# Two attention layers, then a top-two mixture-of-experts feed-forward layer

A Trainium2 kernel in raw Bass, and a series of changes to it. Each change is traced through the code, then its result is given.

The kernel runs eight attention units, four batches in each of two layers, as a software pipeline over `STEPS`: a step projects one unit, takes score maxima for a second, exponentials for a third and weighted sums for a fourth. Products form in the PSUM tensors `SC`, `MX`, `PV` and `PR`; the scalar and vector engines evacuate them, mostly as pairs of fp16 high and low halves, and Pool takes part of the low halves and the normalisation. Normalised token rows are scattered by expert into `zbuf`, tiles of 256 rows pass through `hidden`, `gelu` and `output`, and results return through `ybuf` to be mixed. The bias `b2` enters each 128-row half of an expert tile as one matmul of `pick` with `B2`, whose rows 0 to 7 hold high halves and rows 32 to 39 low halves. Every order between engines comes from explicit counting semaphores.

## The inputs

The reference program's inputs, by name, type and shape:

~~~text
x: float32 [4, 128, 32, 32]
L0_conv_theta_w: float32 [64, 128]
L0_conv_phi_w: float32 [64, 128]
L0_conv_proj_w: float32 [128, 128]
L1_attn_Wk: float32 [128, 128]
L1_attn_bk: float32 [128]
L1_attn_Wq: float32 [128, 128]
L1_attn_bq: float32 [128]
L1_attn_Wv: float32 [128, 128]
L1_attn_bv: float32 [128]
L1_ffn_Wg: float32 [128, 8]
L1_ffn_bg: float32 [8]
L1_ffn_W1: float32 [8, 128, 512]
L1_ffn_b1: float32 [8, 512]
L1_ffn_W2: float32 [8, 512, 128]
L1_ffn_b2: float32 [8, 128]
~~~

## The kernel

This version passes the check below. Parts that the changes do not touch are left out, as marked.

~~~python
import math
from contextlib import ExitStack
import concourse.bass as bass
from concourse import mybir
F32 = mybir.dt.float32
F16 = mybir.dt.float16
BF16 = mybir.dt.bfloat16
I32 = mybir.dt.int32
U32 = mybir.dt.uint32
ALU = mybir.AluOpType
ACT = mybir.ActivationFunctionType
AX = mybir.AxisListType
P = 128
B = 4
S = 1024
T = S // P
TT = B * T
PAIRS = T // 2
UNITS = 2 * B
CE = 64
SCALE = [CE ** -0.5, P ** -0.5]
EPS = 1e-5
WS = 64.0
HALF = 512
VW = P + 1
CST = 128.0
RK = 0.5 ** (1.0 / 3.0)
TOP = 2.0 ** 15
E = 8
HID = 512
HC = HID // P
TR = 2 * P
CAP = TT * P + TR
CT = CAP // TR
MT = TT * P // TR
FIRST = 8
SECOND = 8
REST = TT * P * 2 // TR + E - FIRST - SECOND
NT = TT * P * 2 // TR + E - 1
EARLY = (B - 1) * S * 2 // TR + E - 1
ROW = 2 * P + 4
PADS = E + E
IN_BUFS = 8
Y_BUFS = 20
def build(nc, x, theta_w, phi_w, proj_w, Wk, bk, Wq, bq, Wv, bv, Wg, bg, W1, b1, W2, b2, out):
    ds = bass.ds
    with ExitStack() as ctx:
        def sb(name, shape, dt):
            return ctx.enter_context(nc.sbuf_tensor(name, shape, dt))
        def ps(name, shape, dt=F32):
            return ctx.enter_context(nc.psum_tensor(name, shape, dt))
        def sem(name):
            return ctx.enter_context(nc.semaphore(name))
        X = sb("X", [P, B, S], F32)
        X16 = sb("X16", [P, 2, S], F16)
        X16h, X16l = (X16[:, j] for j in range(2))
        TOK = sb("TOK", [P, TT, P], F32)
        ZZ = sb("ZZ", [P, TT, ROW], F16)
        ZN = ZZ[:, :, 2 * P:ROW].bitcast(I32)
        QK = sb("QK", [P, 3, 4, S], F16)
        QH, QL, KH, KL = (QK[:, :, j, :] for j in range(4))
        VH = sb("VH", [P, 4, T, VW], F16)
        VL = sb("VL", [P, 4, T, P], F16)
        EH = sb("EH", [P, 2, T, S], F16)
        EL = sb("EL", [P, 2, T, S], F16)
        E32 = sb("E32", [P, 2, S], F32)
        mx = sb("mx", [P, T], F32)
        mx16 = sb("mx16", [P, 2, PAIRS], F16)
        ident16 = sb("ident16", [P, P], F16)
        ident32 = sb("ident32", [P, P], F32)
        ones16 = sb("ones16", [P, P], F16)
        B2 = sb("B2", [P, P], F16)
        B232 = sb("B232", [P, P], F32)
        pick = sb("pick", [P, E, P], F16)
        W32 = sb("W32", [P, 5, P], F32)
        W16 = sb("W16", [P, 2, 3, 2, P], F16)
        W0b = sb("W0b", [P, 3, P], F32)
        WT32 = sb("WT32", [P, 2, P], F32)
        nvec = sb("nvec", [P, 1], F32)
        svec = sb("svec", [P, 2], F32)
        rec = sb("rec", [P, 1], F32)
        stats = sb("stats", [P, 2, 6], F32)
        mv = sb("mv", [P, 2, T, 2], F32)
        lnc = sb("lnc", [P, 2], F32)
        lnv = sb("lnv", [P, 2], F32)
        r0 = sb("r0", [P, 2], F32)
# ... lines 87 to 89 left out
        ZC = sb("ZC", [P, 2, P], F32)
        Z = sb("Z", [P, 2, P], F32)
# ... lines 92 to 95 left out
        LG = sb("LG", [P, 2, T, E], F32)
# ... lines 97 to 116 left out
        WT = sb("WT", [P, 2, TT], F32)
# ... lines 118 to 133 left out
        scratch = W32[:].rearrange("p a b -> p (a b)")
        past_at = scratch[:, 0:REST * 2 * E]
        over = scratch[:, REST * 2 * E:REST * 2 * E + E * MT].rearrange("p (e n) -> p e n", e=E)
        jump_at = W0b[:].rearrange("p a b -> p (a b)")
        tabf = sb("tabf", [P, 2, FIRST + SECOND + REST], F32)
        tabi = sb("tabi", [P, 2, FIRST + SECOND + REST], I32)
        padrow = sb("padrow", [P, E], I32)
        ones16f = sb("ones16f", [P, 2 * E], F32)
        W1H = sb("W1H", [P, E * HID], F16)
        W1L = sb("W1L", [P, E * HID], F16)
        W2HL = EL0.rearrange("p (g k d) -> p g k d", g=E * HC, k=2)
        W10b = [t[:].bitcast(F32) for t in (W1H, W1L)]
        Xw = X[:].rearrange("p a b -> p (a b)")
        Xg = Xw.rearrange("p (g d) -> p g d", g=E * HC)
        tin = EH0[:, 0:IN_BUFS * 2 * ROW].rearrange("p (b q r) -> p b q r", q=2, r=ROW)
        zT = EH1[:, 0:4 * TR].rearrange("p (b h r) -> p b h r", b=2, h=2)
        hh, hl = (EH1[:, at:at + 2 * HC * TR].rearrange("p (b r) -> p b r", b=2)
                  for at in (4 * TR, 4 * TR + 2 * HC * TR))
        h32 = E32
        y32 = QK[:].rearrange("p a b c -> p (a b c)").bitcast(F32)[:, 0:Y_BUFS * TR] \
            .rearrange("p (b q c) -> p b q c", b=Y_BUFS, q=2)
        yid = sb("yid", [P, Y_BUFS, 2], U32)
        VL0 = VL[:].rearrange("p a t c -> p (a t c)")
        half = EL1.shape[1] // 2
        yin = [t.bitcast(F32).rearrange("p (t s c) -> p t s c", t=T, s=2)
               for t in (EL1[:, 0:half], EL1[:, half:], VL0, EH0[:, half:])]
        zbuf = nc.dram_tensor("zbuf", [E * CAP + E * TR, ROW], F16, kind="Internal").ap()
        ybuf = nc.dram_tensor("ybuf", [2 * TT * P + PADS * TR, P], F32, kind="Internal").ap()
        SC = ps("SC", [P, 2, HALF])
        MX = ps("MX", [P, S])
        PV = ps("PV", [P, 2, HALF])
        PR = ps("PR", [P, 2, HALF])
        GR = PV[:, 1, 0:3 * P]
        WIDE = [t[:].rearrange("p b n -> p (b n)") for t in (SC, PV)]
# ... lines 168 to 230 left out
        zt_full = sem("zt_full")
        zt_ready = sem("zt_ready")
        h_full = sem("h_full")
        h_ready = sem("h_ready")
        hh_ready = sem("hh_ready")
        hl_ready = sem("hl_ready")
        y_full = sem("y_full")
        yid_ready = sem("yid_ready")
        y_ready = sem("y_ready")
        b2_zeroed = sem("b2_zeroed")
        b2_high = sem("b2_high")
        b2_ready = sem("b2_ready")
        pick_zero = sem("pick_zero")
        picks_made = sem("picks_made")
        y_out = [sem(f"y_out{b}") for b in range(Y_BUFS)]
        y_in = [sem(f"y_in{k}") for k in range(2 * B)]
        mixed = sem("mixed")
        summed = sem("summed")
        o_full = sem("o_full")
        o_ready = sem("o_ready")
        STEPS = range(-2, UNITS + 2)
        def pair_before(s):
            return (s - 2, PAIRS - 1) if s > 1 else None
        def roles(s):
            return (s if 0 <= s < UNITS else None, s - 1 if 0 <= s - 1 < UNITS else None,
                    s + 1 if 0 <= s + 1 < UNITS else None, s + 2 if s + 2 < UNITS + B else None)
        USES = [{"values": (0, 0), "queries": (1, 0), "keys": (2, 0)},
# ... lines 258 to 260 left out
        def uses(v):
            return USES[0 if v < 3 else 1 if v < B else 2 if v < UNITS else 3]
        def per_pair(v, bank):
            return sum(h == bank for h, _ in uses(v).values())
        def whole(v):
            return v is not None and v >= UNITS + 2
        def uses_before(v, bank):
            return (sum(PAIRS * per_pair(w, bank) for w in range(min(v, UNITS + 2)))
                    + (max(0, v - UNITS - 2) if bank == 1 else 0))
        def used(v, name, i):
            bank, k = uses(v)[name]
            return i * per_pair(v, bank) + (uses_before(v, bank) + k)
        def plain(v, bank):
            return 1 if v >= B and bank == 0 else 0
        def highs(v, name, i):
            bank, k = uses(v)[name]
            before = sum(PAIRS * (per_pair(w, bank) - plain(w, bank)) for w in range(min(v, UNITS + 2)))
            return i * (per_pair(v, bank) - plain(v, bank)) + (before + k - plain(v, bank))
        def product(v, name, width=256):
            bank, _ = uses(v)[name]
            return bank, (PR[:, bank, 0:width] if bank < 2 else PV[:, 0, 0:width])
        def rows_product():
            return PR[:, 0, :]
        def rows_half(h):
            return MX[:, h * HALF:(h + 1) * HALF].bitcast(F16)
        def rank_sums(c):
            return MX[:, HALF:HALF + 2 * E * T] if c == 0 else SC[:, 1, 0:2 * E * T]
        def mx_base(s):
            return sum((1 if t + 2 < B else 0) + (T if 0 <= t + 1 < UNITS else 0) + (2 if whole(t + 2) else 0)
                       for t in range(-2, s))
        def mx_pairs(s):
            return mx_base(s) + (1 if s + 2 < B else 0)
        def first_half(g, p):
            return g * 4 + (p - 1)
        def second_half(g, p):
            if isinstance(g, int) and g == PAIRS * UNITS - 1:
                return g * 4 + p + 3
            return g * 4 + (p + 5)
        def late_pair(u, a, i):
            if isinstance(i, int) and i == 0:
                return None if a is None else (a, PAIRS - 1)
            return None if u is None else (u, i - 1)
        def expert_registers(engine, name, n):
            return [engine.alloc_register(f"{name}{b}") for b in range(n)]
        def load_experts(engine, registers, j):
            n = len(registers)
            engine.load(registers, tabi[0:1, 1, ds(j, n)])
        def expert(engine, registers, b):
            return engine.snap(registers[b], min_val=0, max_val=E - 1)
        block = ctx.enter_context(nc.Block())
        @block.sync
        def _(sp):
# ... lines 313 to 323 left out
            for j, bias in enumerate((bq, bk, bv)):
                sp.dma_start(W32[0:1, 2 + j, :], bias).then_inc(b_in, 16)
            sp.wait_ge(g_in, 16 * 2)
            sp.dma_start(Wg32[0:1, :], bg).then_inc(g_in, 16)
            for e in range(E):
                sp.dma_start(W10b[e // PAIRS][:, e % PAIRS * HID:(e % PAIRS + 1) * HID],
                             W1[e, 0, :].partition_broadcast(P)).then_inc(w1_in, 16)
            sp.wait_ge(iotas, 7)
            unused = zbuf[E * CAP:, :].rearrange("(n q p) r -> n p q r", q=2, p=P)
            for n in range(E):
                sp.dma_start(unused[n, :, :, 0:2 * P], zer[:]).then_inc(pad_static, 16)
                sp.dma_start(unused[n, :, :, 2 * P:ROW], padid[:, E + n].bitcast(F16)).then_inc(pad_static, 16)
            for r in (0, 32):
                sp.dma_start(B232[r:r + E, :], b2).then_inc(b2_in, 16)
            def row(m, h):
                sp.wait_ge(mx_scaled, 2 * m + h + 1)
                for t in range(PAIRS):
                    c = h * HALF + t * P
                    sp.dma_start(QL[0:1, m % 3, c:c + P], mx16[:, h, t:t + 1]).then_inc(row_in[h], 16)
            for m in range(UNITS):
                row(m, 0)
                if m == 2:
                    sp.wait_ge(x_lo, B)
                    sp.wait_ge(mx_full, mx_base(1) + 1)
                    sp.dma_start(Xw.rearrange("p (e h) -> p e h", e=E), W1.rearrange("e d h -> d e h")).then_inc(w1_in, 16)
                row(m, 1)
# ... lines 350 to 355 left out
            def pads():
                sp.wait_ge(pad_ready, 1)
                for e in range(E):
                    r = sp.value_load(padrow[0:1, e:e + 1], min_val=e * CAP, max_val=e * CAP + TT * P)
                    pad = zbuf[ds(r, TR), :].rearrange("(q p) r -> p q r", q=2)
                    sp.dma_start(pad[:, :, 0:2 * P], zer[:]).then_inc(pad_done, 16)
                    sp.dma_start(pad[:, :, 2 * P:ROW], padid[:, e].bitcast(F16)).then_inc(pad_done, 16)
            def load_tile(j):
                b = j % IN_BUFS
# ... lines 365 to 369 left out
            H = T // 2
            def load_outputs(k):
                y_rows = ybuf[S * k:S * (k + 1), :].rearrange("(t p s) c -> p t s c", p=P, s=2)
                sp.dma_start(yin[k // 2][:, k % 2 * H:(k % 2 + 1) * H], y_rows).then_inc(y_in[k], 16)
            def store(k):
                sp.wait_ge(o_ready, k + 1)
                c = slice(k % 2 * HALF, (k % 2 + 1) * HALF)
                sp.dma_start(out[k // 2][:, c], X[:, k // 2, c]).then_inc(out_done, 16)
            def written(tiles_):
                for b in range(Y_BUFS):
                    n = len(range(b, tiles_, Y_BUFS))
                    if n:
                        sp.wait_ge(y_out[b], 32 * n)
# ... lines 383 to 408 left out
        def _(pool):
            nc.gpsimd.memset(ident32[:], 0.0).then_inc(zero_ready, 1)
            pool.wait_ge(zero_ready, 1)
            nc.gpsimd.affine_select(out=ident32[:], in_=ident32[:], compare_op=ALU.not_equal, fill=1.0, base=0,
                                    pattern=[[-1, P]], channel_multiplier=1).then_inc(zero_ready, 1)
            pool.wait_ge(zero_ready, 2)
            nc.gpsimd.tensor_copy(ident16[:], ident32[:]).then_inc(const_ready, 1)
            iot = nc.gpsimd.iota
            iot(ZN[:, :, 0], [[2 * P, TT]], base=0, channel_multiplier=2).then_inc(iotas, 1)
            nc.gpsimd.memset(padid[:, :, :, 1], 2 * E).then_inc(iotas, 1)
            iot(padid[:, :, :, 0], [[TR, PADS], [P, 2]], base=2 * TT * P - 1, channel_multiplier=1) \
                .then_inc(iotas, 1)
            nc.gpsimd.memset(zer[:], 0.0).then_inc(iotas, 1)
            kw = dict(channel_multiplier=0, allow_small_or_imprecise_dtypes=True)
            iot(iota_e[:], [[1, E], [0, T]], base=0, **kw).then_inc(iotas, 1)
# ... lines 424 to 427 left out
            iot(start[:], [[CAP, E]], base=0, **kw).then_inc(iotas, 1)
            nc.gpsimd.memset(restart[:], 1.0).then_inc(iotas, 1)
            nc.gpsimd.memset(ones16f[:], 1.0).then_inc(iotas, 1)
            nc.gpsimd.memset(tri[:], 1.0).then_inc(tri_zero, 1)
            pool.wait_ge(tri_zero, 1)
            pool.wait_ge(iotas, 12)
            nc.gpsimd.affine_select(out=tri[:], in_=tri[:], compare_op=ALU.is_gt, fill=0.0, base=0,
                                    pattern=[[1, P]], channel_multiplier=-1).then_inc(iotas, 1)
            nc.gpsimd.memset(restart[:, :, 0:1], 0.0).then_inc(iotas, 1)
            nc.gpsimd.memset(QK[0:CE, :, 1, :], 0.0).then_inc(preset, 1)
            nc.gpsimd.memset(QK[0:CE, :, 3, :], 0.0).then_inc(preset, 1)
            pool.wait_ge(preset, 2)
            nc.gpsimd.memset(QK[0:1, :, 3, :], TOP).then_inc(preset, 1)
            nc.gpsimd.memset(ZZ[:, :, 0:1], CST).then_inc(preset, 1)
            nc.gpsimd.memset(ZZ[:, :, P:P + 1], 0.0).then_inc(preset, 1)
            nc.gpsimd.memset(pick[:], 0.0).then_inc(pick_zero, 1)
            pool.wait_ge(pick_zero, 1)
            for r in (0, 32):
                k = slice(r, r + E)
                nc.gpsimd.tensor_copy(pick[k], ident32[k, k].unsqueeze(2).to_broadcast([E, E, P])) \
                    .then_inc(picks_made, 1)
                pool.wait_ge(picks_made, r // 32 + 1)
            def scatter(t):
                for q in range(2):
                    nc.gpsimd.indirect_dma_start(
                        out=zbuf, out_offset=bass.IndirectOffsetOnAxis(ap=posi[:, q, t:t + 1], axis=0),
                        in_=ZZ[:, t, :], in_offset=None).then_inc(scattered[t // T], 16)
            for s in STEPS:
                u, a, _, _ = roles(s)
                before = pair_before(s)
                if s >= UNITS or (u is None and a is None and before is None):
                    continue
                def normalise(a_, i):
                    n = i + (PAIRS * a_ + 1)
                    t = ds(i * 2 + T * (a_ % B), 2)
                    k = ds(i * 2, 2)
                    def wide(r, first=0):
                        return r.unsqueeze(2).to_broadcast([P, 2, P - first])
                    pool.wait_ge(mv_ready, 2 * i + (T * a_ + 2))
                    nc.gpsimd.tensor_tensor(ZC[:], TOK[:, t, :], wide(mv[:, a_ % 2, k, 0]), ALU.subtract) \
                        .then_inc(zc_ready, 1)
                    pool.wait_ge(zc_ready, n)
                    pool.wait_ge(newton, i * 3 + (3 * PAIRS * a_ + 3))
                    nc.gpsimd.tensor_tensor(ZZ[:, t, 1:P], ZC[:, :, 1:P], wide(rstd[:, a_ % 2, k], 1), ALU.mult)
                    nc.gpsimd.tensor_tensor(Z[:, :, 1:P], ZC[:, :, 1:P], wide(rstd[:, a_ % 2, k], 1), ALU.mult).then_inc(zh_ready, 1)
                def split_last(i):
                    pool.wait_ge(z_ready, i + 1)
                    t = T * (a % B) + 2 * i
                    nc.gpsimd.tensor_tensor(ZZ[:, t:t + 2, P + 1:2 * P], (Z, ZC)[i % 2][:, :, 1:P], ZZ[:, t:t + 2, 1:P],
                                            ALU.subtract).then_inc(z_split, 1)
                def split(a_, i):
                    pool.wait_ge(zh_ready, i + (PAIRS * a_ + 1))
                    t = ds(i * 2 + T * (a_ % B), 2)
                    nc.gpsimd.tensor_tensor(ZZ[:, t, P + 1:2 * P], Z[:, :, 1:P], ZZ[:, t, 1:P], ALU.subtract) \
                        .then_inc(z_split, 1)
                def e_low(w, i):
                    pool.wait_ge(sc_free, second_half(i + PAIRS * w, 1) + 2)
                    c = slice(HALF, S)
                    nc.gpsimd.tensor_tensor(EL[:, w % 2, ds(i * 2, 2), c], E32h[1], EH[:, w % 2, ds(i * 2, 2), c],
                                            ALU.subtract).then_inc(e32_free[1], 1)
# ... lines 488 to 494 left out
                if s < UNITS - 1:
                    def low_weights(i):
                        pool.wait_ge(wexp_scaled, i + 1)
                        c = ds(i * S, S)
                        nc.gpsimd.tensor_tensor(W1L[:, c], Xw[:, c], W1H[:, c], ALU.subtract).then_inc(wexp_lo, 1)
                    if s == 3:
                        pool.wait_ge(w1_in, 16 * (2 + E))
                        for t in W10b:
                            nc.gpsimd.memset(t[0:1, :], 0.0).then_inc(w1_zeroed, 1)
                        pool.wait_ge(w1_zeroed, 2)
                    def expert_rows(i):
                        c = slice(i * S, (i + 1) * S)
                        nc.gpsimd.tensor_tensor(Xw[:, c], Xw[:, c], W10b[i // 2][:, i % 2 * S:(i % 2 + 1) * S],
                                                ALU.subtract).then_inc(w1_augmented, 1)
# ... lines 509 to 522 left out
                else:
                    pair(0, before)
                    for i in range(1, PAIRS):
                        split_last(i - 1)
                        pair(i, None)
                        if i == 2:
                            pool.wait_ge(rows_ready, 1)
                        if i >= 2:
                            scatter(2 * i - 4)
                            scatter(2 * i - 3)
            for t in range(2 * PAIRS - 4, TT):
                if t % T == 0:
                    pool.wait_ge(rows_ready, t // T + 1)
                scatter(t)
            def put(j):
                b = j % Y_BUFS
                pool.wait_ge(y_ready, j + 1)
                for q in range(2):
                    nc.gpsimd.indirect_dma_start(
# ... lines 542 to 546 left out
        def _(pe):
            def mm(o, w, r, start, stop):
                return nc.tensor.matmul(o, w, r, start=start, stop=stop)
            pe.wait_ge(const_ready, 2)
            pe.wait_ge(w_in, 16 * 3)
            nc.tensor.transpose(SC[:, 0, 0:P], W32[:, 0, :], ident32[:])
            nc.tensor.transpose(SC[:, 0, P:2 * P], W32[:, 1, :], ident32[:]).then_inc(wt_full, 1)
            for s in STEPS:
                u, a, m, v = roles(s)
                n_mx = mx_pairs(s)
                def residual_stream():
                    pe.wait_ge(x_in[v], 16)
                    pe.wait_ge(mx_free, n_mx)
                    for t in range(T):
                        last = nc.tensor.transpose(MX[:, t * P:(t + 1) * P], X[:, v, t * P:(t + 1) * P], ident32[:])
                    last.then_inc(mx_full, 1)
# ... lines 563 to 576 left out
                def stream():
                    return (KH[:, v % 3], KL[:, v % 3]) if lay else (X16h, X16l)
# ... lines 579 to 633 left out
                def router(o_, c):
                    mm(o_, X16h[:, c], WG16[:, 0, :], True, False)
                    mm(o_, X16l[:, c], WG16[:, 0, :], False, False)
                    return mm(o_, X16h[:, c], WG16[:, 1, :], False, True)
# ... lines 638 to 644 left out
                def rank(c):
# ... lines 646 to 652 left out
                    mm(rank_sums(c)[:, 0:E * T], tri[:], flat, True, True)
                    mm(rank_sums(c)[:, E * T:], ones16[:, 0:P], flat, True, True).then_inc(rank_full, 1)
                def rows_whole():
                    for h in range(2):
# ... lines 657 to 745 left out
                if s == 0:
                    pe.wait_ge(augmented, 1)
                    nc.tensor.transpose(GR[:, 0:P], W32[:, 2, :], ident32[:])
                    nc.tensor.transpose(GR[:, P:2 * P], W32[:, 3, :], ident32[:]).then_inc(aug_full, 1)
                pair(1, False, second=True)
                if s == 0:
                    pe.wait_ge(aug_copied, 1)
                    mm(GR[:, 2 * P:3 * P], WT32[:, 0, :], WT32[:, 1, :], True, True).then_inc(gram_full, 1)
                with pe.Fori(2, PAIRS) as i:
                    pair(i, False, rest=True)
            FT = [PR[:, h, :].bitcast(F16) for h in range(2)]
# ... lines 757 to 771 left out
                    o_ = WIDE[b % 2][:, c * TR:(c + 1) * TR]
                    w = ds(e * HID + c * P, P)
                    mm(o_, W1H[:, w], zT[:, b % 2, 0, :], True, False)
                    mm(o_, W1H[:, w], zT[:, b % 2, 1, :], False, False)
                    last = mm(o_, W1L[:, w], zT[:, b % 2, 0, :], False, True)
                last.then_inc(h_full, 1)
            def output(j, b, first, carried_over=False):
                pe.wait_ge(hl_ready, j + 1)
                if not first:
                    pe.wait_ge(y_ready, j - 1)
                e = expert(pe, last_experts if carried_over else tile_expert, b % 2 if carried_over else b)
                both = [W2HL[:, ds(e * HC + c, 1), :, :] for c in range(HC)]
                mine = pick[:, ds(e, 1), :]
                for q in range(2):
                    o_ = MX[:, (b % 2) * HALF + q * TR:(b % 2) * HALF + (q + 1) * TR]
                    for c in range(HC):
                        k = slice(c * TR + q * P, c * TR + (q + 1) * P)
                        if c < HC - 1:
                            mm(o_, hh[:, b % 2, k], both[c], c == 0, False)
                            mm(o_[:, 0:P], hl[:, b % 2, k], both[c][:, :, 0, :], False, False)
                        else:
                            mm(o_[:, 0:P], hl[:, b % 2, k], both[c][:, :, 0, :], False, False)
                            mm(o_[:, 0:P], mine, B2[:], False, False)
                            last = mm(o_, hh[:, b % 2, k], both[c], False, True)
                last.then_inc(y_full, 1)
            pe.wait_ge(table_ready, 2)
            pe.wait_ge(wexp_lo, 2 * PAIRS)
            pe.wait_ge(egap_ready, B)
            pe.wait_ge(b2_ready, 1)
            pe.wait_ge(picks_made, 2)
            tile_expert = expert_registers(pe, "pe_expert", IN_BUFS)
            last_experts = expert_registers(pe, "pe_last_expert", 2)
            load_experts(pe, tile_expert, 0)
            rows_T(None, 0, 16)
            rows_T(None, 1, 16)
            hidden(0, 0, True)
            rows_T(2, 2, 16)
            hidden(1, 1, True)
            rows_T(3, 3, 16)
            R = IN_BUFS
            for j in range(2, R):
                hidden(j, j, False)
# ... lines 814 to 848 left out
        def _(act):
            def cp(o, i_, scale=1.0):
                return nc.scalar.activation(o, i_, ACT.Copy, scale=scale)
            nc.scalar.preload_act_table_set("natural_log_exp_and_others")
            act.wait_ge(wt_full, 1)
            for j in range(2):
                for h in range(2):
                    cp(W16[:, 0, j, 0, CE * h:CE * h + CE], SC[:, 0, CE * j:CE * j + CE], WS)
            cp(W16[:, 0, 2, 0, :], SC[:, 0, P:2 * P], WS).then_inc(w_hi, 1)
            def later_weights():
                act.wait_ge(aug_full, 1)
                cp(WT32[:].rearrange("p a b -> p (a b)"), GR[:, 0:2 * P]).then_inc(aug_copied, 1)
                cp(W16[:, 1, 2, 0, :], W32[:, 4, :], WS)
                cp(WG16[:, 0, :], Wg32[:], WS).then_inc(w_hi, 1)
                act.wait_ge(b2_in, 32)
                act.wait_ge(b2_zeroed, 1)
                for r in (0, 32):
                    cp(B2[r:r + E, :], B232[r:r + E, :], WS).then_inc(b2_high, 1)
            def gram_high():
                act.wait_ge(gram_full, 1)
                cp(W16[:, 1, 0, 0, :], GR[:, 2 * P:3 * P], WS).then_inc(w_hi, 1)
            for s in STEPS:
                u, a, m, v = roles(s)
                n_mx = mx_pairs(s)
                def high_x():
                    if v > 0:
                        for h in range(3):
                            act.wait_ge(pr_full[h], uses_before(v, h))
                    act.wait_ge(x_in[v], 16)
                    cp(X16h[:], X[:, v, :]).then_inc(x_hi, 1)
                def residual_stream():
                    act.wait_ge(mx_full, n_mx)
                    cp(TOK[:, T * v:T * v + T, :], MX[:]).then_inc(mx_free, 1)
                if s == 4:
                    act.wait_ge(w1_augmented, PAIRS)
                def first_weights(i):
                    c = ds(i * S, S)
                    cp(W1H[:, c], Xw[:, c], svec[:, 1:2])
                    cp(Xw[:, c], Xw[:, c], svec[:, 1:2]).then_inc(wexp_scaled, 1)
                def transposed(i):
                    bank, product_ = product(v, "rows")
                    act.wait_ge(pr_full[bank], used(v, "rows", i) + 1)
                    o = X16 if v >= UNITS else QK[:, v % 3, 2:4, :]
                    cp(o[:, :, ds(i * 256, 256)], rows_product().rearrange("p (h c) -> p h c", h=2)) \
                        .then_inc(pr_free[bank], 1)
                def values(i):
                    bank, product_ = product(v, "values")
                    act.wait_ge(pr_full[bank], used(v, "values", i) + 1)
                    cp(VH[:, v % 4, ds(i * 2, 2), 0:P], product_, 1 / WS).then_inc(pr_high[bank], 1)
                def projected(name, i):
                    bank, product_ = product(v, name)
                    act.wait_ge(pr_full[bank], used(v, name, i) + 1)
                    c = ds(i * 256, 256)
                    if name == "queries":
                        cp(QH[:, v % 3, c], product_, 1 / WS).then_inc(pr_high[bank], 1)
                    else:
                        cp(KH[0:CE, v % 3, c], product_[0:CE, :], 1 / WS)
                        cp(KL[CE:P, v % 3, c], product_[CE:P, :], 1 / WS).then_inc(pr_high[bank], 1)
                def exponentials(x, i, p, h):
                    g = i + PAIRS * x
                    sc = SCALE[0 if x < B else 1]
                    c = slice(h * HALF, (h + 1) * HALF)
                    if h == 0:
                        act.wait_ge(sc_full, p + 1 if x == 0 and isinstance(i, int) and i == 0 else first_half(g, p))
                    else:
                        act.wait_ge(sc_full, second_half(g, p))
                    if p == 0:
                        act.wait_ge(e32_free[h], g + 1)
                    nc.scalar.activation(E32h[h][:, p, :], SC[:, p, :], ACT.Exp, scale=sc)
                    nc.scalar.activation(EH[:, x % 2, ds(i * 2 + p, 1), c], SC[:, p, :], ACT.Exp, scale=sc) \
                        .then_inc(sc_free, 1)
                def rstds(a_, i):
                    k = i + (PAIRS * a_ + 1)
                    act.wait_ge(mv_ready, 2 * i + (T * a_ + 2))
                    nc.scalar.activation(lnv[:], mv[:, a_ % 2, ds(i * 2, 2), 1], ACT.Ln, bias=lnc[:, 0:1]) \
                        .then_inc(ln_ready, 1)
                    act.wait_ge(ln_ready, k)
                    nc.scalar.activation(r0[:], lnv[:], ACT.Exp, bias=lnc[:, 1:2], scale=-0.5).then_inc(r0_ready, 1)
                def pair(i, before, first=False):
                    late = late_pair(u, a, i)
# ... lines 929 to 952 left out
                def gaps(c):
                    act.wait_ge(gap_ready, c + 1)
                    nc.scalar.activation(egap[:], gap[:], ACT.Exp).then_inc(egap_ready, 1)
                def normalise(a_, i):
                    n = PAIRS * (a_ - UNITS + 2) + i
                    act.wait_ge(shifted, n + 1)
                    act.wait_ge(z_split, PAIRS * a_ + i + (1 if n == 0 else 0))
                    for q in range(2):
                        k = 2 * i + q
# ... lines 962 to 966 left out
                def turned():
                    for h in range(2):
                        act.wait_ge(mx_full, n_mx + h + 1)
                        c = slice(h * HALF, (h + 1) * HALF)
                        cp(X16[:, :, c], rows_half(h).rearrange("p (k c) -> p k c", k=2)).then_inc(mx_free, 1)
                def second_weights():
                    act.wait_ge(wexp_in, 16)
                    for i in range(PAIRS):
                        g = slice(i * T, (i + 1) * T)
                        cp(W2HL[:, g, 0, :], Xg[:, g, :], WS).then_inc(wexp_scaled, 1)
                if s == UNITS - 1:
                    pair(0, before, True)
# ... lines 979 to 1014 left out
            nc.scalar.preload_act_table_set("gelu_and_others")
            act.wait_ge(table_ready, 2)
            def gelu(j):
                b = j % 2
                act.wait_ge(h_full, j + 1)
                if j >= 2:
                    act.wait_ge(hl_ready, j - 1)
                nc.scalar.activation(h32[:, b, :], WIDE[b], ACT.Gelu, scale=1 / WS).then_inc(h_ready, 1)
                act.wait_ge(h_ready, j + 1)
                if j >= 2:
                    act.wait_ge(y_full, j - 1)
                cp(hh[:, b, :], h32[:, b, :]).then_inc(hh_ready, 1)
            for j in range(NT):
                gelu(j)
            for k in range(2 * B):
                act.wait_ge(o_full, k + 1)
                c = slice(k % 2 * HALF, (k % 2 + 1) * HALF)
                cp(X[:, k // 2, c], WIDE[k // 2 % 2][:, c]).then_inc(o_ready, 1)
        @block.vector
        def _(dve):
            nc.vector.memset(nvec[:], -1.0)
            nc.vector.memset(svec[:, 0:1], 1.0)
            nc.vector.memset(svec[:, 1:2], WS).then_inc(vecs, 1)
            nc.vector.memset(ones16[:], 1.0).then_inc(const_ready, 1)
            nc.vector.memset(B2[:], 0.0).then_inc(b2_zeroed, 1)
            dve.wait_ge(vecs, 1)
            nc.vector.memset(nvec[0:1, :], 0.0)
            nc.vector.memset(svec[0:1, 0:1], 1.0 / CST)
            nc.vector.memset(svec[0:1, 1:2], WS / CST).then_inc(vecs, 1)
            nc.vector.memset(VH[:, :, :, P:VW], 1.0)
            nc.vector.memset(done[:], 0.0)
# ... lines 1046 to 1072 left out
                dve.wait_ge(vecs, 3)
                nc.vector.tensor_scalar(Wg32[:], Wg32[:], svec[:, 0:1], None, ALU.mult)
                nc.vector.tensor_scalar(W32[:, 2:5, :], W32[:, 2:5, :], svec[:, 0:1], None, ALU.mult) \
                    .then_inc(augmented, 1)
            def later_weights():
                dve.wait_ge(w_hi, 3)
                for o, i_ in ((W16[:, 1, 0, :, :], GR[:, 2 * P:3 * P]), (W16[:, 1, 2, :, :], W32[:, 4, :])):
                    nc.vector.scalar_tensor_tensor(out=o[:, 1, :], in0=i_, scalar=WS, in1=o[:, 0, :], op0=ALU.mult,
                                                   op1=ALU.subtract).then_inc(w_ready, 1)
                nc.vector.scalar_tensor_tensor(out=WG16[:, 1, :], in0=Wg32[:], scalar=WS, in1=WG16[:, 0, :],
                                               op0=ALU.mult, op1=ALU.subtract).then_inc(w_ready, 1)
                dve.wait_ge(b2_high, 2)
                r = slice(32, 32 + E)
                nc.vector.scalar_tensor_tensor(out=B2[r, :], in0=B232[r, :], scalar=WS, in1=B2[r, :], op0=ALU.mult,
                                               op1=ALU.subtract).then_inc(b2_ready, 1)
            dve.wait_ge(const_ready, 2)
            dve.wait_ge(iotas, 14)
            links = 0
            def link(instruction):
                nonlocal links
                links += 1
                instruction.then_inc(chain, 1)
                dve.wait_ge(chain, links)
            def tops(c):
                lg = LG[:, c % 2]
# ... lines 1098 to 1114 left out
            def weigh(c):
                dve.wait_ge(egap_ready, c + 1)
                link(nc.vector.tensor_scalar(den[:], egap[:], 1.0, WS, ALU.add, ALU.mult))
                w = WT[:, :, T * c:T * c + T]
                link(nc.vector.reciprocal(w[:, 0, :], den[:]))
                link(nc.vector.tensor_tensor(w[:, 1, :], egap[:], w[:, 0, :], ALU.mult))
            def place(c):
                def flat(t):
                    return t[:].rearrange("p e t -> p (e t)")
# ... lines 1124 to 1141 left out
            def counted_tiles(o, op, less):
                link(nc.vector.scalar_tensor_tensor(out=cnt[:], in0=start[:], scalar=float(less), in1=ecap[:],
                                                    op0=ALU.subtract, op1=ALU.subtract))
                link(nc.vector.tensor_tensor(over[:], cnt[:].unsqueeze(2).to_broadcast([P, E, MT]),
                                             tile_ends[:].unsqueeze(1).to_broadcast([P, E, MT]), op))
                link(nc.vector.reduce_sum(o, over[:], AX.X))
# ... lines 1148 to 1183 left out
            for s in STEPS:
# ... lines 1185 to 1189 left out
                if a is not None and a < B:
                    dve.wait_ge(mx_free, mx_pairs(a - 2) + 1)
                def low(o, i_, hi, scale=1 / WS):
                    return nc.vector.scalar_tensor_tensor(out=o, in0=i_, scalar=scale, in1=hi, op0=ALU.mult,
                                                          op1=ALU.subtract)
                def values(i):
                    bank, product_ = product(v, "values")
                    dve.wait_ge(pr_high[bank], highs(v, "values", i) + 1)
                    low(VL[:, v % 4, ds(i * 2, 2), :], product_.rearrange("p (t c) -> p t c", c=P),
                        VH[:, v % 4, ds(i * 2, 2), 0:P]).then_inc(pr_free[bank], 1)
# ... lines 1200 to 1211 left out
                def logits(i):
                    bank, product_ = product(v, "logits", 2 * E)
                    dve.wait_ge(pr_full[bank], used(v, "logits", i) + 1)
                    nc.vector.tensor_scalar(LG[:, v % 2, ds(i * 2, 2), :], product_.rearrange("p (t e) -> p t e", e=E),
                                            1 / WS, None, ALU.mult).then_inc(pr_free[bank], 1)
                def maxima(i, p):
                    dve.wait_ge(mx_full, i * 2 + (n_mx + p + 1))
                    t = i * 2 + p
                    nc.vector.reduce_max(mx[:, t:t + 1], MX[:], AX.X).then_inc(mx_free, 1)
# ... lines 1221 to 1226 left out
                def written(i, p):
                    dve.wait_ge(pv_free, i * 2 + (T * a + p + 3))
                def counted(i, p):
                    dve.wait_ge(stats_ready, i * 2 + (T * a + p + 1))
# ... lines 1231 to 1236 left out
                def e_low_late(w, i):
                    dve.wait_ge(sc_free, second_half(i + PAIRS * w, 1) + 2)
                    c = slice(HALF, S)
                    nc.vector.tensor_tensor(EL[:, w % 2, 2 * i:2 * i + 2, c], E32h[1],
                                            EH[:, w % 2, 2 * i:2 * i + 2, c], ALU.subtract).then_inc(e32_free[1], 1)
                def sums(i, p):
                    k = i * 2 + (T * a + p)
                    dve.wait_ge(pv_full, k + 1)
                    nc.vector.reciprocal(rec[:], PV[:, p, P:VW]).then_inc(rec_ready, 1)
# ... lines 1246 to 1251 left out
                def statistics(i, p):
                    nc.vector.bn_stats(stats[:, p, :], TOK[:, ds(i * 2 + (T * (a % B) + p), 1), :]) \
                        .then_inc(stats_ready, 1)
                def moments(i, p):
                    nc.vector.bn_aggr(mv[:, a % 2, i * 2 + p, :], stats[:, p, :]).then_inc(mv_ready, 1)
                def newton_square(a_, i):
                    dve.wait_ge(r0_ready, i + (PAIRS * a_ + 1))
                    nc.vector.tensor_tensor(nt[:], r0[:], r0[:], ALU.mult).then_inc(newton, 1)
                def newton_slope(a_, i):
                    dve.wait_ge(newton, i * 3 + (3 * PAIRS * a_ + 1))
                    nc.vector.scalar_tensor_tensor(out=nt2[:], in0=mv[:, a_ % 2, 2 * i:2 * i + 2, 1], scalar=EPS,
                                                   in1=nt[:], op0=ALU.add, op1=ALU.mult).then_inc(newton, 1)
                def newton_end(a_, i):
                    dve.wait_ge(newton, i * 3 + (3 * PAIRS * a_ + 2))
                    nc.vector.scalar_tensor_tensor(out=rstd[:, a_ % 2, 2 * i:2 * i + 2], in0=nt2[:],
                                                   scalar=3 * RK * RK, in1=r0[:], op0=ALU.subtract, op1=ALU.mult,
                                                   reverse0=True).then_inc(newton, 1)
# ... lines 1269 to 1410 left out
            FT = [PR[:, h, 0:TR].bitcast(F16) for h in range(2)]
            def rows_T(j):
                dve.wait_ge(zt_full, j + 1)
                nc.vector.tensor_copy(zT[:, j % 2].rearrange("p h r -> p (h r)"), FT[j % 2]).then_inc(zt_ready, 1)
# ... lines 1415 to 1441 left out
            def mixes(ns):
                tiles_ = sorted(set(n // 2 for n in ns))
                for half in range(2):
                    for t in tiles_:
                        mix(2 * t + half)
# ... lines 1447 to 1452 left out
                if j >= 2:
                    output(j - 2)
                if j == FIRST // 2:
                    last_tiles(FIRST + SECOND, REST)
            for j in (NT - 2, NT - 1):
                output(j)
            for k in range(T * B // 2):
                mixes(range(4 * k, 4 * k + 4))
_INS = ["x", "L0_conv_theta_w", "L0_conv_phi_w", "L0_conv_proj_w", "L1_attn_Wk", "L1_attn_bk", "L1_attn_Wq",
        "L1_attn_bq", "L1_attn_Wv", "L1_attn_bv", "L1_ffn_Wg", "L1_ffn_bg", "L1_ffn_W1", "L1_ffn_b1", "L1_ffn_W2",
        "L1_ffn_b2"]
_SHAPES = {"x": (B, P, S), "L1_attn_bk": (1, P), "L1_attn_bq": (1, P), "L1_attn_bv": (1, P),
           "L1_ffn_bg": (1, E), "L1_ffn_b1": (1, E * HID), "L1_ffn_b2": (E, P)}
def kernel(**inputs):
    import numpy as np
    import concourse.bacc as bacc
    from concourse.bass_utils import run_bass_kernel_spmd
    nc = bacc.Bacc("TRN2", target_bir_lowering=False, num_devices=1)
    arrays, args = {}, []
    for name in _INS:
        a = np.ascontiguousarray(inputs[name])
        a = a.reshape(_SHAPES.get(name, a.shape))
        arrays[f"in_{name}_dram"] = a
        args.append(nc.dram_tensor(f"in_{name}_dram", a.shape, mybir.dt.from_np(a.dtype), kind="ExternalInput").ap())
    out = nc.dram_tensor("out_0_dram", (B, P, S), F32, kind="ExternalOutput").ap()
    build(nc, *args, out)
    r = run_bass_kernel_spmd(nc, [arrays], core_ids=[0])
    return r.results[0]["out_0_dram"].reshape(B, P, 32, 32)
~~~

## The check

Each version is built for the chip and then run in the instruction-level simulator with its race detector on. The run must end, and the outputs must be finite and agree with the reference within bounds. A version can fail by a data race (a PSUM bank conflict among them), a semaphore race, a deadlock, NaN or inf, wrong values, a read of memory that it has not written, or a refusal by the build. The simulator fills memory that was never written with NaN and refuses most reads of bytes that still belong to an earlier tile.

## Change 1, to the kernel above

~~~diff
--- before.py
+++ after.py
@@ -1082,7 +1082,7 @@
                 nc.vector.scalar_tensor_tensor(out=WG16[:, 1, :], in0=Wg32[:], scalar=WS, in1=WG16[:, 0, :],
                                                op0=ALU.mult, op1=ALU.subtract).then_inc(w_ready, 1)
                 dve.wait_ge(b2_high, 2)
-                r = slice(32, 32 + E)
+                r = slice(32, 33)
                 nc.vector.scalar_tensor_tensor(out=B2[r, :], in0=B232[r, :], scalar=WS, in1=B2[r, :], op0=ALU.mult,
                                                op1=ALU.subtract).then_inc(b2_ready, 1)
             dve.wait_ge(const_ready, 2)
@@ -1462,7 +1462,7 @@
         "L1_attn_bq", "L1_attn_Wv", "L1_attn_bv", "L1_ffn_Wg", "L1_ffn_bg", "L1_ffn_W1", "L1_ffn_b1", "L1_ffn_W2",
         "L1_ffn_b2"]
 _SHAPES = {"x": (B, P, S), "L1_attn_bk": (1, P), "L1_attn_bq": (1, P), "L1_attn_bv": (1, P),
-           "L1_ffn_bg": (1, E), "L1_ffn_b1": (1, E * HID), "L1_ffn_b2": (E, P)}
+           "L1_ffn_bg": (1, E), "L1_ffn_b1": (1, E * HID), "L1_ffn_b2": (1, E * P)}
 def kernel(**inputs):
     import numpy as np
     import concourse.bacc as bacc
~~~

The vector engine's low-half update of `B2` now covers row 32 alone, and `b2` is passed with shape `(1, E * P)` in place of `(E, P)`. Two things are to be checked: whether `b2` in its new shape fits the transfers into `B232[r:r + E, :]`, and whether rows 33 to 39 of `B2` hold what the `pick` matmul must add for each expert.

`b2` now has 1 × 1024 elements, and `B232[r:r + E, :]` has 8 × 128, also 1024, in row-major order. The kernel's `row` likewise moves `mx16[:, h, t:t + 1]`, 128 × 1, into `QL[0:1, m % 3, c:c + P]`, 1 × 128. Element 128e + c of `b2` lands in row r + e, column c, so `B232` receives the values it needs in rows 0 to 7 and 32 to 39.

The scalar engine's `cp(B2[r:r + E, :], B232[r:r + E, :], WS)` writes fp16(64·b2) into rows 0 to 7 and again into rows 32 to 39. The vector engine then replaces row 32 alone by the remainder, 64·b2 minus the high half. Rows 33 to 39 keep the high half.

`pick[k]` comes from `ident32[k, k]`, so for expert e the line `mm(o_[:, 0:P], mine, B2[:], False, False)` adds rows e and 32 + e. Expert 0 gets high plus low. Experts 1 to 7 get high plus high, twice their bias, and the mixed outputs carry that error.

Verdict: it gives wrong values.

Result: the version gave wrong values.

~~~text
output 0 (4, 128, 32, 32): relative error 6.501e-02 (under 2e-2 is asked for); farthest at (1, 42, 31, 6): 0.24217885732650757 for 0.5060173869132996
~~~

## Change 2, to the kernel above

~~~diff
--- before.py
+++ after.py
@@ -861,9 +861,8 @@
                 cp(W16[:, 1, 2, 0, :], W32[:, 4, :], WS)
                 cp(WG16[:, 0, :], Wg32[:], WS).then_inc(w_hi, 1)
                 act.wait_ge(b2_in, 32)
-                act.wait_ge(b2_zeroed, 1)
                 for r in (0, 32):
-                    cp(B2[r:r + E, :], B232[r:r + E, :], WS).then_inc(b2_high, 1)
+                    cp(B2[r:r + 1, :], B232[r:r + 1, :], WS).then_inc(b2_high, 1)
             def gram_high():
                 act.wait_ge(gram_full, 1)
                 cp(W16[:, 1, 0, 0, :], GR[:, 2 * P:3 * P], WS).then_inc(w_hi, 1)
~~~

The scalar engine now writes one row of `B2` per block, rows 0 and 32, instead of `E` rows, and no longer waits for `b2_zeroed`. Two things are to be checked: whether rows `e` and `32 + e` of `B2` still sum to each expert's scaled bias within the bounds, and whether another chain orders the memset of `B2` before the scalar engine's copies.

`nc.vector.memset(B2[:], 0.0)` clears every row. The scalar engine then writes fp16(64·b2[0]) into rows 0 and 32. The vector engine's update still covers rows 32 to 39: row 32 becomes the low half, while rows 33 to 39 become 64·b2[e] minus 0, rounded to fp16. `pick` adds rows e and 32 + e. Expert 0 gets high plus low; experts 1 to 7 get 0 plus fp16(64·b2[e]), off by at most one part in 2048 of the bias. That is ordinary rounding.

The memset is among the vector engine's first instructions. The later scaling of `W32[:, 2:5, :]` increments `augmented`; the tensor engine waits for it at `s == 0` before the transposes that give `aug_full`; `later_weights` on the scalar engine opens with `act.wait_ge(aug_full, 1)`. The Trainium skill's "PSUM — Partial Sum Buffer" calls the vector queue strict FIFO. The increment of `augmented` sits on a vector compute instruction later than the memset of `B2` and covers it, so the zeros precede both copies.

Verdict: it passes the check.

Result: the version passed the check.

## Change 3, on top of change 2

This one passes the check and is taken as given; later changes start from it.

~~~diff
--- before.py
+++ after.py
@@ -69,9 +69,7 @@
         ident16 = sb("ident16", [P, P], F16)
         ident32 = sb("ident32", [P, P], F32)
         ones16 = sb("ones16", [P, P], F16)
-        B2 = sb("B2", [P, P], F16)
-        B232 = sb("B232", [P, P], F32)
-        pick = sb("pick", [P, E, P], F16)
+        B2 = sb("B2", [P, E * P], F16)
         W32 = sb("W32", [P, 5, P], F32)
         W16 = sb("W16", [P, 2, 3, 2, P], F16)
         W0b = sb("W0b", [P, 3, P], F32)
@@ -143,6 +141,7 @@
         W1L = sb("W1L", [P, E * HID], F16)
         W2HL = EL0.rearrange("p (g k d) -> p g k d", g=E * HC, k=2)
         W10b = [t[:].bitcast(F32) for t in (W1H, W1L)]
+        B232 = TOK[:, (B - 1) * T:B * T, :].rearrange("p t c -> p (t c)")
         Xw = X[:].rearrange("p a b -> p (a b)")
         Xg = Xw.rearrange("p (g d) -> p g d", g=E * HC)
         tin = EH0[:, 0:IN_BUFS * 2 * ROW].rearrange("p (b q r) -> p b q r", q=2, r=ROW)
@@ -240,8 +239,6 @@
         b2_zeroed = sem("b2_zeroed")
         b2_high = sem("b2_high")
         b2_ready = sem("b2_ready")
-        pick_zero = sem("pick_zero")
-        picks_made = sem("picks_made")
         y_out = [sem(f"y_out{b}") for b in range(Y_BUFS)]
         y_in = [sem(f"y_in{k}") for k in range(2 * B)]
         mixed = sem("mixed")
@@ -333,8 +330,9 @@
             for n in range(E):
                 sp.dma_start(unused[n, :, :, 0:2 * P], zer[:]).then_inc(pad_static, 16)
                 sp.dma_start(unused[n, :, :, 2 * P:ROW], padid[:, E + n].bitcast(F16)).then_inc(pad_static, 16)
+            sp.wait_ge(b2_zeroed, 1)
             for r in (0, 32):
-                sp.dma_start(B232[r:r + E, :], b2).then_inc(b2_in, 16)
+                sp.dma_start(B232[r:r + 1, :], b2).then_inc(b2_in, 16)
             def row(m, h):
                 sp.wait_ge(mx_scaled, 2 * m + h + 1)
                 for t in range(PAIRS):
@@ -440,13 +438,6 @@
             nc.gpsimd.memset(QK[0:1, :, 3, :], TOP).then_inc(preset, 1)
             nc.gpsimd.memset(ZZ[:, :, 0:1], CST).then_inc(preset, 1)
             nc.gpsimd.memset(ZZ[:, :, P:P + 1], 0.0).then_inc(preset, 1)
-            nc.gpsimd.memset(pick[:], 0.0).then_inc(pick_zero, 1)
-            pool.wait_ge(pick_zero, 1)
-            for r in (0, 32):
-                k = slice(r, r + E)
-                nc.gpsimd.tensor_copy(pick[k], ident32[k, k].unsqueeze(2).to_broadcast([E, E, P])) \
-                    .then_inc(picks_made, 1)
-                pool.wait_ge(picks_made, r // 32 + 1)
             def scatter(t):
                 for q in range(2):
                     nc.gpsimd.indirect_dma_start(
@@ -781,7 +772,7 @@
                     pe.wait_ge(y_ready, j - 1)
                 e = expert(pe, last_experts if carried_over else tile_expert, b % 2 if carried_over else b)
                 both = [W2HL[:, ds(e * HC + c, 1), :, :] for c in range(HC)]
-                mine = pick[:, ds(e, 1), :]
+                bias = B2[:, ds(e * P, P)]
                 for q in range(2):
                     o_ = MX[:, (b % 2) * HALF + q * TR:(b % 2) * HALF + (q + 1) * TR]
                     for c in range(HC):
@@ -791,14 +782,13 @@
                             mm(o_[:, 0:P], hl[:, b % 2, k], both[c][:, :, 0, :], False, False)
                         else:
                             mm(o_[:, 0:P], hl[:, b % 2, k], both[c][:, :, 0, :], False, False)
-                            mm(o_[:, 0:P], mine, B2[:], False, False)
+                            mm(o_[:, 0:P], ones16[:], bias, False, False)
                             last = mm(o_, hh[:, b % 2, k], both[c], False, True)
                 last.then_inc(y_full, 1)
             pe.wait_ge(table_ready, 2)
             pe.wait_ge(wexp_lo, 2 * PAIRS)
             pe.wait_ge(egap_ready, B)
             pe.wait_ge(b2_ready, 1)
-            pe.wait_ge(picks_made, 2)
             tile_expert = expert_registers(pe, "pe_expert", IN_BUFS)
             last_experts = expert_registers(pe, "pe_last_expert", 2)
             load_experts(pe, tile_expert, 0)
@@ -877,6 +867,8 @@
                     cp(X16h[:], X[:, v, :]).then_inc(x_hi, 1)
                 def residual_stream():
                     act.wait_ge(mx_full, n_mx)
+                    if v == B - 1:
+                        act.wait_ge(b2_ready, 1)
                     cp(TOK[:, T * v:T * v + T, :], MX[:]).then_inc(mx_free, 1)
                 if s == 4:
                     act.wait_ge(w1_augmented, PAIRS)
@@ -1081,7 +1073,7 @@
                 nc.vector.scalar_tensor_tensor(out=WG16[:, 1, :], in0=Wg32[:], scalar=WS, in1=WG16[:, 0, :],
                                                op0=ALU.mult, op1=ALU.subtract).then_inc(w_ready, 1)
                 dve.wait_ge(b2_high, 2)
-                r = slice(32, 32 + E)
+                r = slice(32, 33)
                 nc.vector.scalar_tensor_tensor(out=B2[r, :], in0=B232[r, :], scalar=WS, in1=B2[r, :], op0=ALU.mult,
                                                op1=ALU.subtract).then_inc(b2_ready, 1)
             dve.wait_ge(const_ready, 2)
@@ -1461,7 +1453,7 @@
         "L1_attn_bq", "L1_attn_Wv", "L1_attn_bv", "L1_ffn_Wg", "L1_ffn_bg", "L1_ffn_W1", "L1_ffn_b1", "L1_ffn_W2",
         "L1_ffn_b2"]
 _SHAPES = {"x": (B, P, S), "L1_attn_bk": (1, P), "L1_attn_bq": (1, P), "L1_attn_bv": (1, P),
-           "L1_ffn_bg": (1, E), "L1_ffn_b1": (1, E * HID), "L1_ffn_b2": (E, P)}
+           "L1_ffn_bg": (1, E), "L1_ffn_b1": (1, E * HID), "L1_ffn_b2": (1, E * P)}
 def kernel(**inputs):
     import numpy as np
     import concourse.bacc as bacc
~~~

## Change 4, on top of change 3

~~~diff
--- before.py
+++ after.py
@@ -1073,7 +1073,7 @@
                 nc.vector.scalar_tensor_tensor(out=WG16[:, 1, :], in0=Wg32[:], scalar=WS, in1=WG16[:, 0, :],
                                                op0=ALU.mult, op1=ALU.subtract).then_inc(w_ready, 1)
                 dve.wait_ge(b2_high, 2)
-                r = slice(32, 33)
+                r = slice(32, 32 + E)
                 nc.vector.scalar_tensor_tensor(out=B2[r, :], in0=B232[r, :], scalar=WS, in1=B2[r, :], op0=ALU.mult,
                                                op1=ALU.subtract).then_inc(b2_ready, 1)
             dve.wait_ge(const_ready, 2)
@@ -1453,7 +1453,7 @@
         "L1_attn_bq", "L1_attn_Wv", "L1_attn_bv", "L1_ffn_Wg", "L1_ffn_bg", "L1_ffn_W1", "L1_ffn_b1", "L1_ffn_W2",
         "L1_ffn_b2"]
 _SHAPES = {"x": (B, P, S), "L1_attn_bk": (1, P), "L1_attn_bq": (1, P), "L1_attn_bv": (1, P),
-           "L1_ffn_bg": (1, E), "L1_ffn_b1": (1, E * HID), "L1_ffn_b2": (1, E * P)}
+           "L1_ffn_bg": (1, E), "L1_ffn_b1": (1, E * HID), "L1_ffn_b2": (E, P)}
 def kernel(**inputs):
     import numpy as np
     import concourse.bacc as bacc
~~~

The vector engine's low-half update of `B2` widens from row 32 to rows 32 to 39, and `b2` is passed with shape `(E, P)` again. Two things are to be checked: whether rows 33 to 39 of `B232` have been written when that update reads them, and whether `b2` in this shape fits the transfers into `B232[r:r + 1, :]`.

`B232` is `TOK[:, (B - 1) * T:B * T, :]`, token tiles 24 to 31, 1024 fp32 columns per partition. The transfers `sp.dma_start(B232[r:r + 1, :], b2)` with r at 0 and 32 fill partitions 0 and 32. The copy that fills all partitions there is `cp(TOK[:, T * v:T * v + T, :], MX[:])` at `v == B - 1`, and it stands behind `act.wait_ge(b2_ready, 1)`. The increment for that wait comes from the very update that the diff widens. When the update reads `in0=B232[r, :]` with r from 32 to 39, partition 32 is written and partitions 33 to 39 are not. The read takes in 7 × 4096 bytes that hold nothing.

In its new shape `b2` has 8 × 128 = 1024 elements, and `B232[r:r + 1, :]` has 1 × 1024, so the transfer fits by count but still fills one partition.

A second fault lies behind the first: `ones16` adds all 128 rows of `B2`, so rows 33 to 39 must stay zero. The matmul waits for `b2_ready`, so the unwritten read comes first.

Verdict: it reads memory that it has not written, or goes out of bounds.

Result: the version read memory that it had not written, or went out of bounds.

~~~text
RuntimeError: Attempt to read data for sbuf tensor TOK (id: 8) accessed memory that's partially uninitialized
~~~
